# A change to a kernel

A Trainium2 kernel in raw Bass. Each change is traced through the code before it is run; then its result is given, and at the end why.

## The inputs

From the reference program:

~~~python
kernel_name = 'mk_recurrent_d1_jaxref_r4_19575c'
_drawn_inputs = setup_inputs
def setup_inputs(seed: int=0):
    np.random.seed(seed)
    _w = jnp.asarray
    def _L0_attn_setup():
        import jax, jax.numpy as jnp
        import numpy as np
        def soft_clamp(x, lo, hi, sharpness):
            c = (hi + lo) / 2.0
            r = (hi - lo) / 2.0
            xn = (x - c) / (r + 1e-08)
            return jnp.tanh(xn * sharpness) / sharpness * r + c
        key = jax.random.key(seed)
        ks = jax.random.split(key, 7)
        B, L, D, N = (2, 512, 256, 16)
        x = jax.random.normal(ks[0], (B, L, D), dtype=jnp.float32)
        Wdt = jax.random.normal(ks[1], (D, D), dtype=jnp.float32) * 0.02
        bdt = jnp.full((D,), -2.0, dtype=jnp.float32)
        WB = jax.random.normal(ks[2], (N, D), dtype=jnp.float32) * (1.0 / np.sqrt(D))
        WC = jax.random.normal(ks[3], (N, D), dtype=jnp.float32) * (1.0 / np.sqrt(D))
        A_log = jax.random.normal(ks[4], (D, N), dtype=jnp.float32) * 0.1
        Dp = jnp.full((D,), 0.1, dtype=jnp.float32)
        return {'x': x, 'Wdt': Wdt, 'bdt': bdt, 'WB': WB, 'WC': WC, 'A_log': A_log, 'Dp': Dp}
    _L0_attn_in = _L0_attn_setup()
    def _L0_ffn_setup():
        import jax, jax.numpy as jnp
        import numpy as np
        import math
        N_EXP = 8
        TOP_K = 2
        CAPACITY_FACTOR = 1.25
        def _capacity(num_tokens):
            cap = math.floor(TOP_K * CAPACITY_FACTOR * num_tokens / N_EXP)
            cap += cap % 2
            return int(cap)
        key = jax.random.key(seed)
        k1, k2, k3, k4 = jax.random.split(key, 4)
        B, C, d = (4, 256, 256)
        x = jax.random.normal(k1, (B, C, d), dtype=jnp.float32)
        w_g = jax.random.normal(k2, (d, N_EXP), dtype=jnp.float32) * 0.02
        c_fc = jax.random.normal(k3, (N_EXP, d, 4 * d), dtype=jnp.float32) * 0.02
        c_proj = jax.random.normal(k4, (N_EXP, 4 * d, d), dtype=jnp.float32) * 0.02
        return {'x': x, 'w_g': w_g, 'c_fc': c_fc, 'c_proj': c_proj}
    _L0_ffn_in = _L0_ffn_setup()
    _d = {'L0_attn_x': _L0_attn_in['x'], 'L0_attn_Wdt': _L0_attn_in['Wdt'], 'L0_attn_bdt': _L0_attn_in['bdt'], 'L0_attn_WB': _L0_attn_in['WB'], 'L0_attn_WC': _L0_attn_in['WC'], 'L0_attn_A_log': _L0_attn_in['A_log'], 'L0_attn_Dp': _L0_attn_in['Dp'], 'L0_ffn_w_g': _L0_ffn_in['w_g'], 'L0_ffn_c_fc': _L0_ffn_in['c_fc'], 'L0_ffn_c_proj': _L0_ffn_in['c_proj']}
    _x0 = _d['L0_attn_x']
    _d['L0_attn_x'] = jax.random.normal(jax.random.fold_in(jax.random.key(seed), 1), (4, 1024, 256), dtype=_x0.dtype)
    del _x0
    return _d
def setup_inputs(seed=0):
    import zlib
    import numpy as np
    out = dict(_drawn_inputs(seed))
    spreads = {'L0_attn_bdt': (-2.0, 0.6), 'L0_attn_Dp': (0.10000000149011612, 0.6)}
    factors = {'L0_attn_Wdt': 8.0, 'L0_attn_A_log': 8.0}
    for name, (base, spread) in spreads.items():
        noise = np.random.default_rng([zlib.crc32(name.encode()), seed]).standard_normal(out[name].shape)
        drawn = base * np.exp(spread * noise) if base else spread * noise
        out[name] = jnp.asarray(drawn.astype(out[name].dtype))
    for name, factor in factors.items():
        out[name] = (out[name] * factor).astype(out[name].dtype)
    return out
~~~

## The kernel

This version passes the check below. Parts that the changes do not touch are left out, as marked.

~~~python
from contextlib import ExitStack
import concourse.bass as bass
from concourse import mybir
NB, NT, D, NS = 4, 1024, 256, 16
NE, CAP, FF = 8, 1280, 1024
P = 128
DH = D // P
TOK = NB * NT
TILES = TOK // P
CH = NT // P
HALF = 64
NHALF = NT // HALF
BLK = 16
NBLK = NT // BLK
BPB = P // BLK
QUAD = 4
RING = 2 * BLK
SLOTS = NE * CAP
TS = 256
TPE = CAP // TS
PADROWS = 2 * TS
TRASH = SLOTS + PADROWS
XE_ROWS = TRASH + 2 * TOK
YPAD = 2 * BLK
FC = FF // P
CLAMP = 20.0
DT_LO, DT_HI, SHARP = 0.001, 0.1, 0.5
DT_C, DT_R = (DT_HI + DT_LO) / 2, (DT_HI - DT_LO) / 2
WIN = 2 * BLK - 1
NG = NB * DH
CONSTS = 20
def build(nc, x, wdtT, bdt, wb, wc, a_log, dpar, w_g, c_fc, c_proj, out):
    f32, bf16, i32 = mybir.dt.float32, mybir.dt.bfloat16, mybir.dt.int32
    ALU, ACT, AX = mybir.AluOpType, mybir.ActivationFunctionType, mybir.AxisListType
    ctx = ExitStack()
    with ctx:
        def sb(name, shape, dt=f32):
            return ctx.enter_context(nc.sbuf_tensor(name, shape, dt))
        def sem(name):
            return ctx.enter_context(nc.semaphore(name))
        xe = nc.dram_tensor("xe", (XE_ROWS, D), f32, kind="Internal").ap()
        ye = nc.dram_tensor("ye", (SLOTS, D), f32, kind="Internal").ap()
        feed = nc.dram_tensor("feed", (NHALF + 1, P, 2, NB * DH * HALF), f32, kind="Internal").ap()
        dx = nc.dram_tensor("dx", (NT + YPAD, NB, D), f32, kind="Internal").ap()
        ys = nc.dram_tensor("ys", (NT + YPAD, NB, D), f32, kind="Internal").ap()
# ... lines 46 to 51 left out
        pick = sb("pick", [P, BLK, P])
# ... lines 53 to 61 left out
        ARENA = 40704
        arena = sb("arena", [P, ARENA])
        at = [0]
        def take(n):
            at[0] += n
            assert at[0] <= ARENA, at[0]
            return arena[:, at[0] - n:at[0]]
        SD = NB * DH * HALF
        tanhb = take(2 * P * HALF).rearrange("p (f s t) -> p f s t", f=2, t=HALF)
        stage = take(2 * 2 * SD).rearrange("p (f w s) -> p f w s", f=2, w=2)
        da = take(RING * P).rearrange("p (t d) -> p t d", d=P)
# ... lines 73 to 75 left out
        xt = take(DH * TS).rearrange("p (k s) -> p k s", k=DH)
        hid = take(FC * TS).rearrange("p (k s) -> p k s", k=FC)
        xrow = take(2 * D).rearrange("p (c d) -> p c d", c=2)
        yrow = take(2 * D).rearrange("p (c d) -> p c d", c=2)
        wf = sb("wf", [P, DH, FF])
        wp = sb("wp", [P, FC, D])
        yx = take(2 * P).rearrange("p (w d) -> p w d", w=2)
        dxt = take(P)
        vv = take(P)
        junk = take(2 * P).rearrange("p (f d) -> p f d", f=2)
# ... lines 86 to 93 left out
        at2 = [0]
        def lay(n):
            at2[0] += n
            assert at2[0] <= ARENA, at2[0]
            return arena[:, at2[0] - n:at2[0]]
# ... lines 99 to 115 left out
        JT = TILES
# ... lines 117 to 139 left out
        def end(n):
            at3[0] += n
            assert at3[0] <= ARENA, at3[0]
            return arena[:, at3[0] - n:at3[0]]
        GR = 4
# ... lines 145 to 151 left out
        ps = [ctx.enter_context(nc.psum_tensor(f"ps{i}", [P, 512], f32)) for i in range(8)]
# ... lines 153 to 200 left out
        s_ready = sem("s_ready")
        ac_ready = sem("ac_ready")
        ta_ps = sem("ta_ps")
        exp_done = sem("exp_done")
        tu_ps = sem("tu_ps")
        u_done = sem("u_done")
        be_stage = sem("be_stage")
        tanh_done = sem("tanh_done")
        stage_in = sem("stage_in")
        cs_ready = sem("cs_ready")
        win_ready = sem("win_ready")
        y_done = sem("y_done")
        y_sb = sem("y_sb")
        x0_ps = sem("x0_ps")
        y_out = sem("y_out")
        dx_in = sem("dx_in")
        xrow_in = sem("xrow_in")
        xt_tp = sem("xt_tp")
        xt_in = sem("xt_in")
        mm1_ps = sem("mm1_ps")
        gelu_done = sem("gelu_done")
        mm2_ps = sem("mm2_ps")
        ye_sb = sem("ye_sb")
        ye_out = sem("ye_out")
        wf_in = sem("wf_in")
        wp_in = sem("wp_in")
# ... lines 227 to 238 left out
        out_tok = out.rearrange("b (i p) d -> p b i d", p=P)
        work = []
        for i in range(TPE):
            work += [("up", i, j, 4) for j in range(FC // 2)] + [("turn", i, 0, 4)] + [("down", i, c, 8) for c in range(2)]
        total = sum(w[3] for w in work)
        by_block, n = [[] for _ in range(BPB)], 0
        for w in work:
            by_block[min(BPB - 1, n * BPB // total)].append(w)
            n += w[3]
        block = ctx.enter_context(nc.Block())
        @block.sync
        def _(sp):
# ... lines 251 to 255 left out
            sp.dma_start(wg_sb, w_g.rearrange("(k p) m -> p k m", p=P)).then_inc(ld_w, 16)
            sp.dma_start(bdt_sb, bdt.rearrange("(k p) -> p k", p=P), allow_slow_non_contiguous=True).then_inc(ld_v, 16)
            sp.dma_start(alog.rearrange("p (k n) -> p k n", k=DH), a_log.rearrange("(k p) n -> p k n", p=P)).then_inc(ld_v, 16)
            sp.dma_start(dpb, dpar.rearrange("(a d) -> a d", a=1).broadcast_to([P, D])).then_inc(ld_v, 16)
# ... lines 260 to 267 left out
            for i in range(CH):
                sp.wait_ge(fst_ready, i + 1)
                for h in range(2):
                    sp.dma_start(feed[2 * i + h], fst[:, i % 2, h, :, :]).then_inc(fst_done[i % 2], 16)
            sp.dma_start(feed[NHALF], fst[:, 1, 1, :, :]).then_inc(fst_done[0], 16)
            sp.wait_ge(fst_done[0], 16 * (CH + 1))
            sp.wait_ge(fst_done[1], 16 * CH)
# ... lines 275 to 279 left out
            sp.sem_inc(ye_out, 1)
            sp.dma_start(stage[:, 0, :, :], feed[0]).then_inc(stage_in, 16)
            sp.dma_start(xrow, xe[0:TS, :].rearrange("(c p) d -> p c d", p=P)).then_inc(xrow_in, 16)
            sp.wait_ge(xt_tp, 1)
            sp.dma_start(xrow, xe[TS:2 * TS, :].rearrange("(c p) d -> p c d", p=P)).then_inc(xrow_in, 16)
            def load_dx(n, at):
                sp.wait_ge(y_done, n + 1)
                sp.dma_start(dxt, dx[at, :, :].rearrange("t b (k d) -> (t b k) d", k=DH)).then_inc(dx_in, 16)
            def store_y(n, at):
                sp.wait_ge(y_sb, n + 2)
                sp.dma_start(ys[at, :, :].rearrange("t b (k d) -> (t b k) d", k=DH), yx[:, 0, :]).then_inc(y_out, 16)
            with sp.Fori(0, CH) as m:
                sp.wait_ge(mm1_ps, m * (TPE * FC // 2) + 1)
                sp.dma_start(wf[:, :, :], c_fc[bass.ds(m, 1), :, :].rearrange("e (k p) f -> p (e k) f", p=P)).then_inc(wf_in, 16)
                sp.wait_ge(mm2_ps, m * (TPE * 2) + 1)
                sp.dma_start(wp[:, :, :], c_proj[bass.ds(m, 1), :, :].rearrange("e (k p) d -> p (e k) d", p=P)).then_inc(wp_in, 16)
                for g in range(BPB):
                    if g % 4 == 0:
                        f = g // 4
                        sp.wait_ge(tanh_done, m * 2 + f + 1)
                        sp.dma_start(stage[:, 1 - f, :, :].rearrange("p w s -> p (w s)"),
                                     feed[bass.ds(m * 2 + f + 1, 1), :, :, :].rearrange("h p w s -> p (h w s)")).then_inc(stage_in, 16)
                    load_dx(m * BPB + g, bass.ds(m * P + g * BLK, BLK))
                    for kind, i, j, _ in by_block[g]:
                        if kind == "turn":
                            sp.wait_ge(xt_tp, m * TPE + i + 2)
                            sp.dma_start(xrow, xe[bass.ds(m * CAP + (i + 2) * TS, TS), :]
                                         .rearrange("(c p) d -> p c d", p=P)).then_inc(xrow_in, 16)
                        if kind == "down" and j == 1:
                            sp.wait_ge(ye_sb, m * TPE + i + 2)
                            sp.dma_start(ye[bass.ds(m * CAP + i * TS, TS), :]
                                         .rearrange("(c p) d -> p c d", p=P), yrow).then_inc(ye_out, 16)
                    store_y(m * BPB + g, bass.ds(m * P + g * BLK, BLK))
            for n in range(NBLK, NBLK + 2):
                load_dx(n, slice(n * BLK, (n + 1) * BLK))
                store_y(n, slice(n * BLK, (n + 1) * BLK))
            sp.wait_ge(tanh_done, NHALF + 1)
            sp.wait_ge(ta_ps, NT // QUAD + 1)
            sp.wait_ge(y_out, 16 * (NBLK + 2) + 1)
            for i in range(CH):
                if i >= 2:
# ... lines 321 to 330 left out
            sp.wait_ge(padz, 16 * (NB + 1))
            sp.wait_ge(ye_out, 16 * NE * TPE + 1)
        @block.gpsimd
        def _(pool):
            g = nc.gpsimd
            n = [0]
            def made(ins):
                n[0] += 1
                ins.then_inc(consts, 1)
# ... lines 340 to 377 left out
            pool.wait_ge(route_ready, 1)
            pool.wait_ge(xn_ready, CH)
            for b in range(NB):
                for i in range(CH):
                    for k in range(2):
                        g.indirect_dma_start(
                            out=xe, out_offset=bass.IndirectOffsetOnAxis(ap=dst_i[:, k, b * CH + i:b * CH + i + 1], axis=0),
                            in_=xnat[:, b, i, :], in_offset=None,
                            bounds_check=XE_ROWS - 1, oob_is_err=True).then_inc(scat_done, 16)
            pool.wait_ge(scat_done, 16 * 2 * TILES)
            pool.sem_inc(loop_go, 1)
            pool.wait_ge(loop_go, 5)
            g.memset(win, 0.0).then_inc(init_win, 1)
            g.memset(sv, 1.0).then_inc(init_win, 1)
            pool.wait_ge(init_win, 2)
            pool.sem_inc(win_ready, 1)
            pool.sem_inc(s_ready, BLK)
            def scale_of(slot, count):
                pool.wait_ge(m_ready, count)
                g.tensor_tensor(sv[:, slot, 1:2], mx, neghalf[:, 0:1], ALU.pow).then_inc(s_ready, 1)
            def windows(half, ccols, count, blk):
                pool.wait_ge(s_ready, count)
                g.tensor_tensor(cs, ccols, sv[:, half * BLK:(half + 1) * BLK, 1], ALU.mult).then_inc(cs_ready, 1)
                pool.wait_ge(cs_ready, blk)
                pool.wait_ge(y_done, blk + 1)
                g.tensor_tensor(win[:, :, BLK - 1, :], cs.unsqueeze(2).broadcast_to([P, BLK, NG]),
                                winmask[:, :].unsqueeze(1).broadcast_to([P, BLK, NG]), ALU.mult).then_inc(win_ready, 1)
# ... lines 405 to 409 left out
            scale_of(RING - 1, NT + 1 + BLK)
            windows(1, ccol[:, NT:NT + BLK], NT + 1 + BLK, NBLK + 1)
            pool.wait_ge(ye_out, 16 * NE * TPE + 1)
            pool.wait_ge(tanh_done, NHALF + 1)
            pool.wait_ge(ta_ps, NT // QUAD + 1)
            for i in range(CH):
                if i >= 2:
                    pool.wait_ge(f_ready, NB * (i - 1))
                for b in range(NB):
                    for k, to in enumerate((g0, g1)):
                        g.indirect_dma_start(
                            out=to[:, i % 2, b, :], out_offset=None, in_=ye,
                            in_offset=bass.IndirectOffsetOnAxis(ap=src_i[:, k, b * CH + i:b * CH + i + 1], axis=0),
                            bounds_check=SLOTS - 1, oob_is_err=True).then_inc(fin_g[i % 2], 16)
        @block.vector
        def _(dve):
            v = nc.vector
            links = [0]
            def link(ins):
                links[0] += 1
                ins.then_inc(stat_chain, 1)
                dve.wait_ge(stat_chain, links[0])
            mvt = mv[:, :, :].rearrange("p (b i) s -> p b i s", b=NB)
            def statistics(i):
                dve.wait_ge(ld_x[i], 16)
                for b in range(NB):
                    last = v.bn_stats(out=stats[:, i % 2, b, :], in_=xnat[:, b, i, :])
                link(last)
                for b in range(NB):
                    last = v.bn_aggr(out=mvt[:, b, i, :], in_=stats[:, i % 2, b, :])
                link(last)
                v.tensor_scalar(vare[:, i, :], mvt[:, :, i, 1], 1e-5, None, ALU.add).then_inc(stat_ready, 1)
            def normalize(i):
                dve.wait_ge(rstd_ready, i + 1)
                for b in range(NB):
                    j = b * CH + i
                    last = v.tensor_scalar(xnat[:, b, i, :], xnat[:, b, i, :], mv[:, j, 0:1], rstd[:, j:j + 1],
                                           ALU.subtract, ALU.mult)
                last.then_inc(xn_ready, 1)
                dve.wait_ge(xn_ready, i + 1)
                if i >= 2:
                    dve.wait_ge(dx_done[i % 2], 16 * (i // 2))
                v.tensor_tensor(dxn[:, i % 2, :, :], xnat[:, :, i, :], dpb.unsqueeze(1).broadcast_to([P, NB, D]),
                                ALU.mult).then_inc(dxn_ready, 1)
# ... lines 454 to 469 left out
            def hop(ins):
                hops[0] += 1
                ins.then_inc(rt_chain, 1)
                dve.wait_ge(rt_chain, hops[0])
# ... lines 474 to 547 left out
            with dve.Fori(0, NT // RING) as r:
                for k in range(RING):
                    before = (k - 1) % RING
                    now = r * RING + (k + 1 + BLK)
                    dve.wait_ge(h_ready, now)
                    if k % QUAD == 0:
                        dve.wait_ge(exp_done, r * (RING // QUAD) + (k // QUAD + 3))
                    v.tensor_tensor(vv, hr[:, before, :], da[:, k, :], ALU.mult).then_inc(v_ready, 1)
                    dve.wait_ge(q_ready, now)
                    v.tensor_scalar(mx, qv, 1.0, None, ALU.max).then_inc(m_ready, 1)
                    dve.wait_ge(v_ready, now)
                    if k % QUAD == 0:
                        dve.wait_ge(u_done, r * (RING // QUAD) + (k // QUAD + 2))
                    v.tensor_tensor_reduce(out=junk[:, 0, :], in0=vv, in1=ur[:, k, :], scale=2.0, scalar=0.0,
                                           op0=ALU.mult, op1=ALU.add, accum_out=ac[:, 1:2])
# ... lines 563 to 569 left out
                    if k % BLK == 0:
                        dve.wait_ge(y_done, r * 2 + (k // BLK + 2))
                        dve.wait_ge(be_stage, r * 2 + (k // BLK + 1))
                    v.scalar_tensor_tensor(hr[:, k, :], vv, sv[:, before, 1:2], ur[:, k, :], ALU.mult, ALU.add)\
                        .then_inc(h_ready, 1)
# ... lines 575 to 578 left out
            dve.wait_ge(q_ready, NT + 1 + BLK)
            v.tensor_scalar(mx, qv, 1.0, None, ALU.max).then_inc(m_ready, 1)
            def last_product(i):
                f = i % 2
                dve.wait_ge(silu_done, i + 1)
                dve.wait_ge(fin_x[f], 16 * (i // 2 + 1))
                dve.wait_ge(fin_y[f], 16 * (i // 2 + 1))
                v.tensor_tensor(sl[:, f], sl[:, f], yl[:, f], ALU.mult).then_inc(f_mul, 1)
                dve.wait_ge(f_mul, i + 1)
                if i >= 2:
                    dve.wait_ge(o_out[f], 16 * (i // 2))
                v.tensor_tensor(ol[:, f], sl[:, f], xl[:, f], ALU.add).then_inc(o_ready, 1)
# ... lines 591 to 606 left out
        def _(act):
            a = nc.scalar
            links = [0]
            def link(ins):
                links[0] += 1
                ins.then_inc(act_chain, 1)
                act.wait_ge(act_chain, links[0])
# ... lines 614 to 634 left out
            act.wait_ge(gap_ready, 1)
            a.activation(pw[:, 3, :], pw[:, 0, :], ACT.Exp).then_inc(gap_exp, 1)
            for i in range(CH):
                act.wait_ge(sp_ready, i + 1)
                a.activation(spl[:, i], spl[:, i], ACT.Tanh, bias=dtbias[:, :], scale=SHARP / (DT_R + 1e-8)).then_inc(th_ready, 1)
            for i in range(CH):
                act.wait_ge(fst_ready, i + 1)
# ... lines 642 to 649 left out
            act.wait_ge(sq_ready, CH)
            act.sem_inc(loop_go, 1)
            act.wait_ge(loop_go, 5)
            act.sem_inc(exp_done, 2)
            act.sem_inc(u_done, 1)
            act.sem_inc(gelu_done, 2)
            act.sem_inc(ye_sb, 1)
            def tanh_ops(f, first, count):
                src = stage[:, f, 0, :].rearrange("p (b k t) -> p b k t", b=NB, k=DH)
                dst = tanhb[:, f, :, :].rearrange("p (b k n) t -> p b k n t", b=NB, k=DH)
                for c in range(first, first + count):
                    k, n_ = divmod(c, NS)
                    last = a.activation(dst[:, :, k, n_, :], src[:, :, k, :], ACT.Tanh, scale=a16[:, c:c + 1])
                return last
            act.wait_ge(a_ready, 1)
            act.wait_ge(stage_in, 16)
            tanh_ops(0, 0, DH * NS).then_inc(tanh_done, 1)
            act.wait_ge(x0_ps, 1)
            a.activation(yx[:, 1, :], ps[3][:, P:2 * P], ACT.Copy).then_inc(y_sb, 1)
            act.wait_ge(xt_tp, 1)
            a.activation(xt.rearrange("p k s -> p (k s)"), ps[6][:, :], ACT.Copy).then_inc(xt_in, 1)
            def y_out_of_psum(n):
                act.wait_ge(y_done, n + 2)
                act.wait_ge(y_out, n * 16 + 1)
                a.activation(yx.rearrange("p w d -> p (w d)"), ps[3][:, 0:2 * P], ACT.Copy).then_inc(y_sb, 1)
            with act.Fori(0, CH) as m:
                for g in range(BPB):
                    half = g % 2
                    act.wait_ge(q_ready, m * P + (g * BLK + 1))
                    a.activation(ring_be[:, half * BLK:(half + 1) * BLK, :], be[:, bass.ds(m * P + g * BLK, BLK), :],
                                 ACT.Copy).then_inc(be_stage, 1)
                    act.wait_ge(be_stage, m * BPB + (g + 1))
                    for q in range(BLK // QUAD):
                        t = half * BLK + q * QUAD
                        quads = m * (P // QUAD) + (g * (BLK // QUAD) + q)
                        act.wait_ge(ta_ps, quads + 2)
                        a.activation(da[:, t:t + QUAD, :].rearrange("p t d -> p (t d)"), ps[q % 2][:, :], ACT.Exp, scale=16.0)\
                            .then_inc(exp_done, 1)
                        act.wait_ge(tu_ps, quads + 1)
                        for j in range(QUAD):
                            last = a.activation(ur[:, t + j, :], ps[2][:, j * P:(j + 1) * P], ACT.Copy,
                                                scale=ring_be[:, t + j, 0:1])
                        last.then_inc(u_done, 1)
                    y_out_of_psum(m * BPB + g)
                    for kind, i, j, _ in by_block[g]:
                        if kind == "up":
                            if j == 0:
                                act.wait_ge(mm2_ps, m * (TPE * 2) + (i * 2 + 1))
                            act.wait_ge(mm1_ps, m * (TPE * FC // 2) + (i * FC // 2 + j + 2))
                            a.activation(hid[:, 2 * j:2 * j + 2, :].rearrange("p c s -> p (c s)"), ps[4 + j % 2][:, :],
                                         ACT.Gelu).then_inc(gelu_done, 1)
                        elif kind == "turn":
                            act.wait_ge(xt_tp, m * TPE + (i + 2))
                            a.activation(xt.rearrange("p k s -> p (k s)"), ps[6][:, :], ACT.Copy).then_inc(xt_in, 1)
                        elif j == 1:
                            act.wait_ge(mm2_ps, m * (TPE * 2) + (i * 2 + 3))
                            act.wait_ge(ye_out, m * (16 * TPE) + (i * 16 + 1))
                            a.activation(yrow.rearrange("p c d -> p (c d)"), ps[7][:, :], ACT.Copy).then_inc(ye_sb, 1)
                    f = g // 4
                    if g % 4 == 0:
                        act.wait_ge(stage_in, m * 32 + (16 * (f + 2)))
                        act.wait_ge(ta_ps, m * (P // QUAD) + (f * (HALF // QUAD) + 1))
                    last = tanh_ops(1 - f, 8 * (g % 4), 8)
                    if g % 4 == 3:
                        last.then_inc(tanh_done, 1)
            for n in range(NBLK, NBLK + 2):
                y_out_of_psum(n)
            for i in range(CH):
                act.wait_ge(f_ready, NB * (i + 1))
# ... lines 719 to 722 left out
        def _(pe):
# ... lines 724 to 759 left out
            t.matmul(ps[7][:, :], lows, flat, start=True, stop=True)
            t.matmul(ps[6][:, :], ones[:, :], flat, start=True, stop=True).then_inc(rank_ps, 1)
            for i in range(CH):
                pe.wait_ge(sq_ready, i + 1)
# ... lines 764 to 769 left out
                pe.wait_ge(sqb_ready, i + 1)
                t.matmul(ps[5][:, P:2 * P], bsum[:, :], sqb, start=True, stop=True).then_inc(e_ps, 1)
            pe.wait_ge(e_ps, CH)
            pe.sem_inc(loop_go, 1)
# ... lines 774 to 777 left out
            pe.sem_inc(ta_ps, 1)
            def turn_rows(n):
                for k in range(DH):
                    for c in range(2):
                        last = t.transpose(ps[6][:, k * TS + c * P:k * TS + (c + 1) * P], xrow[:, c, k * P:(k + 1) * P], ident[:, :])
                return last
            pe.wait_ge(xrow_in, 16)
            turn_rows(0).then_inc(xt_tp, 1)
            def turn_inputs(f, block_):
                c = block_ * P
                return t.transpose(ps[3][:, P:2 * P], stage[:, f, 1, c:c + P], ident[:, :])
            pe.wait_ge(stage_in, 16)
            turn_inputs(0, 0).then_inc(x0_ps, 1)
            def output(n, count):
                pe.wait_ge(win_ready, n + 1)
                pe.wait_ge(h_ready, count)
                pe.wait_ge(dx_in, (n + 1) * 16)
                pe.wait_ge(y_sb, n + 1)
            def output_products(half, following):
                if following is not None:
                    turn_inputs(*following)
                t.matmul(ps[3][:, 0:P], ident[:, :], dxt, start=True, stop=False)
                for j in range(BLK):
                    last = t.matmul(ps[3][:, 0:P], win[:, j, BLK - 1 - j:2 * BLK - 1 - j, :].rearrange("p c g -> p (c g)"), hr[:, half * BLK + j, :],
                                    start=False, stop=j == BLK - 1)
                last.then_inc(y_done, 1)
            pe.wait_ge(h_ready, BLK + 1)
            with pe.Fori(0, CH) as m:
                for g in range(BPB):
                    f = g // 4
                    if g % 4 == 0:
                        pe.wait_ge(tanh_done, m * 2 + (f + 1))
                        pe.wait_ge(stage_in, m * 32 + 16 * (f + 1))
                    for q in range(BLK // QUAD):
                        quads = m * (P // QUAD) + (g * (BLK // QUAD) + q)
                        pe.wait_ge(exp_done, quads + 1)
                        for j in range(QUAD):
                            s = (g % 4) * BLK + q * QUAD + j
                            last = t.transpose(ps[q % 2][:, j * P:(j + 1) * P], tanhb[:, f, :, s], ident[:, :])
                        last.then_inc(ta_ps, 1)
                        pe.wait_ge(u_done, quads + 1)
                        if q == 0:
                            pe.wait_ge(y_sb, m * BPB + (g + 1))
                        for j in range(QUAD):
                            last = t.matmul(ps[2][:, j * P:(j + 1) * P], pick[:, q * QUAD + j, :], yx[:, 1, :], start=True, stop=True)
                        last.then_inc(tu_ps, 1)
                    output(m * BPB + g, m * P + (g * BLK + 1))
                    if g % 4 == 3:
                        pe.wait_ge(stage_in, m * 32 + 16 * (f + 2))
                    output_products(g % 2, ((g + 1) // 4 % 2, (g + 1) % 4))
                    for kind, i, j, _ in by_block[g]:
                        if kind == "up":
                            if j == 0:
                                if i == 0:
                                    pe.wait_ge(wf_in, m * 16 + 16)
                                pe.wait_ge(xt_in, m * TPE + (i + 1))
                            pe.wait_ge(gelu_done, m * (TPE * FC // 2) + (i * FC // 2 + j + 1))
                            for c in range(2):
                                for k in range(DH):
                                    last = t.matmul(ps[4 + j % 2][:, c * TS:(c + 1) * TS],
                                                    wf[:, k, (2 * j + c) * P:(2 * j + c + 1) * P], xt[:, k, :],
                                                    start=k == 0, stop=k == DH - 1)
                            last.then_inc(mm1_ps, 1)
                        elif kind == "turn":
                            pe.wait_ge(xrow_in, m * (16 * TPE) + 16 * (i + 2))
                            turn_rows(i + 1).then_inc(xt_tp, 1)
                        else:
                            if j == 0:
                                if i == 0:
                                    pe.wait_ge(wp_in, m * 16 + 16)
                                pe.wait_ge(gelu_done, m * (TPE * FC // 2) + ((i + 1) * FC // 2 + 2))
                                pe.wait_ge(ye_sb, m * TPE + (i + 1))
                            for k in range(FC):
                                last = t.matmul(ps[7][:, j * D:(j + 1) * D], hid[:, k, j * P:(j + 1) * P], wp[:, k, :],
                                                start=k == 0, stop=k == FC - 1)
                            last.then_inc(mm2_ps, 1)
            for n in range(NBLK, NBLK + 2):
                output(n, (n - 1) * BLK + BLK + 1)
                output_products(n % 2, None)
def kernel(**inputs):
    import numpy as _np
    import concourse.bacc as _bacc
    from concourse import mybir as _mybir
    from concourse.bass_utils import run_bass_kernel_spmd as _run
    def state_columns(w):
        wt = _np.transpose(w)
        return _np.ascontiguousarray(_np.concatenate([wt] * DH, axis=1))
    laid = {
        "x": inputs["L0_attn_x"],
        "wdtT": _np.ascontiguousarray(_np.transpose(inputs["L0_attn_Wdt"])),
        "bdt": inputs["L0_attn_bdt"],
        "wb": state_columns(inputs["L0_attn_WB"]),
        "wc": state_columns(inputs["L0_attn_WC"]),
        "a_log": inputs["L0_attn_A_log"],
        "dpar": inputs["L0_attn_Dp"],
        "w_g": inputs["L0_ffn_w_g"],
        "c_fc": inputs["L0_ffn_c_fc"],
        "c_proj": inputs["L0_ffn_c_proj"],
    }
    nc = _bacc.Bacc("TRN2", target_bir_lowering=False, num_devices=1)
    arrays, args = {}, []
    for name, a in laid.items():
        a = _np.ascontiguousarray(a)
        arrays[f"in_{name}"] = a
        args.append(nc.dram_tensor(f"in_{name}", a.shape, _mybir.dt.from_np(a.dtype), kind="ExternalInput").ap())
    out = nc.dram_tensor("out_0", (NB, NT, D), _mybir.dt.float32, kind="ExternalOutput").ap()
    build(nc, *args, out)
    r = _run(nc, [arrays], core_ids=[0])
    return r.results[0]["out_0"]
~~~

## The check

Each version is built for the chip and then run in the instruction-level simulator with its race detector on. The run must end, and the outputs must be finite and agree with the reference within bounds. A version can fail by a data race, a semaphore race, a deadlock, NaN or inf, wrong values, a read of memory that it has not written, or a refusal by the build. The simulator fills memory that was never written with NaN and refuses most reads of bytes that still belong to an earlier tile. The race detector takes semaphore waits and drains, with what follows from them, as order. Queue order serves between TensorE's matmuls and transposes, except in the row-tile case below; on another engine it does not order a compute instruction's write after an earlier compute instruction's read, whatever the distance. It also counts as data races, when nothing orders them, two engines on one PSUM bank and 32-partition quadrant, reads included; two matmuls from different row tiles of one tiling mode into one bank and quadrant; and two Pool instructions in which different Q7 cores both read or both write the same 16 partitions, the cores being counted from each operand's start partition. A wait on an engine's compute instruction covers its earlier compute instructions. Most reads of SBUF or PSUM bytes last written under another tensor's name are refused, padding included.

## Change 1, to the kernel above

~~~diff
--- before.py
+++ after.py
@@ -14,6 +14,7 @@
 NBLK = NT // BLK
 BPB = P // BLK
 QUAD = 4
+QPB = BLK // QUAD
 RING = 2 * BLK
 SLOTS = NE * CAP
 TS = 256
@@ -79,7 +80,8 @@
         yrow = take(2 * D).rearrange("p (c d) -> p c d", c=2)
         wf = sb("wf", [P, DH, FF])
         wp = sb("wp", [P, FC, D])
-        yx = take(2 * P).rearrange("p (w d) -> p w d", w=2)
+        ysb = take(P)
+        xin = take(P)
         dxt = take(P)
         vv = take(P)
         junk = take(2 * P).rearrange("p (f d) -> p f d", f=2)
@@ -201,7 +203,7 @@
         s_ready = sem("s_ready")
         ac_ready = sem("ac_ready")
         ta_ps = sem("ta_ps")
-        exp_done = sem("exp_done")
+        da_done = sem("da_done")
         tu_ps = sem("tu_ps")
         u_done = sem("u_done")
         be_stage = sem("be_stage")
@@ -211,7 +213,9 @@
         win_ready = sem("win_ready")
         y_done = sem("y_done")
         y_sb = sem("y_sb")
-        x0_ps = sem("x0_ps")
+        x_ps = sem("x_ps")
+        x_sb = sem("x_sb")
+        decay_ready = sem("decay_ready")
         y_out = sem("y_out")
         dx_in = sem("dx_in")
         xrow_in = sem("xrow_in")
@@ -239,11 +243,11 @@
         out_tok = out.rearrange("b (i p) d -> p b i d", p=P)
         work = []
         for i in range(TPE):
-            work += [("up", i, j, 4) for j in range(FC // 2)] + [("turn", i, 0, 4)] + [("down", i, c, 8) for c in range(2)]
+            work += [("up", i, j, 4) for j in range(FC // 2)] + [("turn", i, 0, 1)] + [("down", i, c, 8) for c in range(2)]
         total = sum(w[3] for w in work)
-        by_block, n = [[] for _ in range(BPB)], 0
+        by_quad, n = [[] for _ in range(P // QUAD)], 0
         for w in work:
-            by_block[min(BPB - 1, n * BPB // total)].append(w)
+            by_quad[min(P // QUAD - 1, (n + w[3] // 2) * (P // QUAD) // total)].append(w)
             n += w[3]
         block = ctx.enter_context(nc.Block())
         @block.sync
@@ -286,8 +290,17 @@
                 sp.wait_ge(y_done, n + 1)
                 sp.dma_start(dxt, dx[at, :, :].rearrange("t b (k d) -> (t b k) d", k=DH)).then_inc(dx_in, 16)
             def store_y(n, at):
-                sp.wait_ge(y_sb, n + 2)
-                sp.dma_start(ys[at, :, :].rearrange("t b (k d) -> (t b k) d", k=DH), yx[:, 0, :]).then_inc(y_out, 16)
+                sp.wait_ge(y_sb, n + 1)
+                sp.dma_start(ys[at, :, :].rearrange("t b (k d) -> (t b k) d", k=DH), ysb).then_inc(y_out, 16)
+            def experts_rows(m, kind, i, j):
+                if kind == "turn":
+                    sp.wait_ge(xt_tp, m * TPE + i + 2)
+                    sp.dma_start(xrow, xe[bass.ds(m * CAP + (i + 2) * TS, TS), :]
+                                 .rearrange("(c p) d -> p c d", p=P)).then_inc(xrow_in, 16)
+                if kind == "down" and j == 1:
+                    sp.wait_ge(ye_sb, m * TPE + i + 2)
+                    sp.dma_start(ye[bass.ds(m * CAP + i * TS, TS), :]
+                                 .rearrange("(c p) d -> p c d", p=P), yrow).then_inc(ye_out, 16)
             with sp.Fori(0, CH) as m:
                 sp.wait_ge(mm1_ps, m * (TPE * FC // 2) + 1)
                 sp.dma_start(wf[:, :, :], c_fc[bass.ds(m, 1), :, :].rearrange("e (k p) f -> p (e k) f", p=P)).then_inc(wf_in, 16)
@@ -300,16 +313,11 @@
                         sp.dma_start(stage[:, 1 - f, :, :].rearrange("p w s -> p (w s)"),
                                      feed[bass.ds(m * 2 + f + 1, 1), :, :, :].rearrange("h p w s -> p (h w s)")).then_inc(stage_in, 16)
                     load_dx(m * BPB + g, bass.ds(m * P + g * BLK, BLK))
-                    for kind, i, j, _ in by_block[g]:
-                        if kind == "turn":
-                            sp.wait_ge(xt_tp, m * TPE + i + 2)
-                            sp.dma_start(xrow, xe[bass.ds(m * CAP + (i + 2) * TS, TS), :]
-                                         .rearrange("(c p) d -> p c d", p=P)).then_inc(xrow_in, 16)
-                        if kind == "down" and j == 1:
-                            sp.wait_ge(ye_sb, m * TPE + i + 2)
-                            sp.dma_start(ye[bass.ds(m * CAP + i * TS, TS), :]
-                                         .rearrange("(c p) d -> p c d", p=P), yrow).then_inc(ye_out, 16)
+                    for kind, i, j, _ in sum(by_quad[g * QPB:g * QPB + 2], []):
+                        experts_rows(m, kind, i, j)
                     store_y(m * BPB + g, bass.ds(m * P + g * BLK, BLK))
+                    for kind, i, j, _ in sum(by_quad[g * QPB + 2:(g + 1) * QPB], []):
+                        experts_rows(m, kind, i, j)
             for n in range(NBLK, NBLK + 2):
                 load_dx(n, slice(n * BLK, (n + 1) * BLK))
                 store_y(n, slice(n * BLK, (n + 1) * BLK))
@@ -551,7 +559,7 @@
                     now = r * RING + (k + 1 + BLK)
                     dve.wait_ge(h_ready, now)
                     if k % QUAD == 0:
-                        dve.wait_ge(exp_done, r * (RING // QUAD) + (k // QUAD + 3))
+                        dve.wait_ge(da_done, r * (RING // QUAD) + (k // QUAD + 3))
                     v.tensor_tensor(vv, hr[:, before, :], da[:, k, :], ALU.mult).then_inc(v_ready, 1)
                     dve.wait_ge(q_ready, now)
                     v.tensor_scalar(mx, qv, 1.0, None, ALU.max).then_inc(m_ready, 1)
@@ -650,7 +658,7 @@
             act.wait_ge(sq_ready, CH)
             act.sem_inc(loop_go, 1)
             act.wait_ge(loop_go, 5)
-            act.sem_inc(exp_done, 2)
+            act.sem_inc(da_done, 2)
             act.sem_inc(u_done, 1)
             act.sem_inc(gelu_done, 2)
             act.sem_inc(ye_sb, 1)
@@ -661,57 +669,71 @@
                     k, n_ = divmod(c, NS)
                     last = a.activation(dst[:, :, k, n_, :], src[:, :, k, :], ACT.Tanh, scale=a16[:, c:c + 1])
                 return last
+            def decay_ops(f):
+                for c in range(4):
+                    flat = tanhb[:, f, c * 32:(c + 1) * 32, :].rearrange("p s t -> p (s t)")
+                    last = a.activation(flat, flat, ACT.Exp, scale=16.0)
+                return last
             act.wait_ge(a_ready, 1)
             act.wait_ge(stage_in, 16)
             tanh_ops(0, 0, DH * NS).then_inc(tanh_done, 1)
-            act.wait_ge(x0_ps, 1)
-            a.activation(yx[:, 1, :], ps[3][:, P:2 * P], ACT.Copy).then_inc(y_sb, 1)
+            act.wait_ge(tanh_done, 1)
+            decay_ops(0).then_inc(decay_ready, 1)
             act.wait_ge(xt_tp, 1)
             a.activation(xt.rearrange("p k s -> p (k s)"), ps[6][:, :], ACT.Copy).then_inc(xt_in, 1)
+            def inputs_out_of_psum(n):
+                act.wait_ge(x_ps, n + 1)
+                a.activation(xin, ps[3][:, P:2 * P], ACT.Copy).then_inc(x_sb, 1)
+            inputs_out_of_psum(0)
             def y_out_of_psum(n):
                 act.wait_ge(y_done, n + 2)
                 act.wait_ge(y_out, n * 16 + 1)
-                a.activation(yx.rearrange("p w d -> p (w d)"), ps[3][:, 0:2 * P], ACT.Copy).then_inc(y_sb, 1)
+                a.activation(ysb, ps[3][:, 0:P], ACT.Copy).then_inc(y_sb, 1)
             with act.Fori(0, CH) as m:
                 for g in range(BPB):
-                    half = g % 2
+                    half, f = g % 2, g // 4
                     act.wait_ge(q_ready, m * P + (g * BLK + 1))
                     a.activation(ring_be[:, half * BLK:(half + 1) * BLK, :], be[:, bass.ds(m * P + g * BLK, BLK), :],
                                  ACT.Copy).then_inc(be_stage, 1)
-                    act.wait_ge(be_stage, m * BPB + (g + 1))
-                    for q in range(BLK // QUAD):
+                    for q in range(QPB):
                         t = half * BLK + q * QUAD
-                        quads = m * (P // QUAD) + (g * (BLK // QUAD) + q)
+                        quads = m * (P // QUAD) + (g * QPB + q)
                         act.wait_ge(ta_ps, quads + 2)
-                        a.activation(da[:, t:t + QUAD, :].rearrange("p t d -> p (t d)"), ps[q % 2][:, :], ACT.Exp, scale=16.0)\
-                            .then_inc(exp_done, 1)
+                        a.activation(da[:, t:t + QUAD, :].rearrange("p t d -> p (t d)"), ps[q % 2][:, :], ACT.Copy)\
+                            .then_inc(da_done, 1)
+                        if q == 0:
+                            act.wait_ge(be_stage, m * BPB + (g + 1))
                         act.wait_ge(tu_ps, quads + 1)
                         for j in range(QUAD):
                             last = a.activation(ur[:, t + j, :], ps[2][:, j * P:(j + 1) * P], ACT.Copy,
                                                 scale=ring_be[:, t + j, 0:1])
                         last.then_inc(u_done, 1)
-                    y_out_of_psum(m * BPB + g)
-                    for kind, i, j, _ in by_block[g]:
-                        if kind == "up":
-                            if j == 0:
-                                act.wait_ge(mm2_ps, m * (TPE * 2) + (i * 2 + 1))
-                            act.wait_ge(mm1_ps, m * (TPE * FC // 2) + (i * FC // 2 + j + 2))
-                            a.activation(hid[:, 2 * j:2 * j + 2, :].rearrange("p c s -> p (c s)"), ps[4 + j % 2][:, :],
-                                         ACT.Gelu).then_inc(gelu_done, 1)
-                        elif kind == "turn":
-                            act.wait_ge(xt_tp, m * TPE + (i + 2))
-                            a.activation(xt.rearrange("p k s -> p (k s)"), ps[6][:, :], ACT.Copy).then_inc(xt_in, 1)
-                        elif j == 1:
-                            act.wait_ge(mm2_ps, m * (TPE * 2) + (i * 2 + 3))
-                            act.wait_ge(ye_out, m * (16 * TPE) + (i * 16 + 1))
-                            a.activation(yrow.rearrange("p c d -> p (c d)"), ps[7][:, :], ACT.Copy).then_inc(ye_sb, 1)
-                    f = g // 4
-                    if g % 4 == 0:
-                        act.wait_ge(stage_in, m * 32 + (16 * (f + 2)))
-                        act.wait_ge(ta_ps, m * (P // QUAD) + (f * (HALF // QUAD) + 1))
-                    last = tanh_ops(1 - f, 8 * (g % 4), 8)
+                        if q == 1:
+                            y_out_of_psum(m * BPB + g)
+                        for kind, i, j, _ in by_quad[g * QPB + q]:
+                            if kind == "up":
+                                if j == 0:
+                                    act.wait_ge(mm2_ps, m * (TPE * 2) + (i * 2 + 1))
+                                act.wait_ge(mm1_ps, m * (TPE * FC // 2) + (i * FC // 2 + j + 2))
+                                a.activation(hid[:, 2 * j:2 * j + 2, :].rearrange("p c s -> p (c s)"), ps[4 + j % 2][:, :],
+                                             ACT.Gelu).then_inc(gelu_done, 1)
+                            elif kind == "turn":
+                                act.wait_ge(xt_tp, m * TPE + (i + 2))
+                                a.activation(xt.rearrange("p k s -> p (k s)"), ps[6][:, :], ACT.Copy).then_inc(xt_in, 1)
+                            elif j == 1:
+                                act.wait_ge(mm2_ps, m * (TPE * 2) + (i * 2 + 3))
+                                act.wait_ge(ye_out, m * (16 * TPE) + (i * 16 + 1))
+                                a.activation(yrow.rearrange("p c d -> p (c d)"), ps[7][:, :], ACT.Copy).then_inc(ye_sb, 1)
+                        if q == QPB - 1:
+                            inputs_out_of_psum(m * BPB + (g + 1))
+                        if g % 4 == 0 and q == 0:
+                            act.wait_ge(stage_in, m * 32 + (16 * (f + 2)))
+                            act.wait_ge(ta_ps, m * (P // QUAD) + (f * (HALF // QUAD) + 1))
+                        last = tanh_ops(1 - f, 2 * (QPB * (g % 4) + q), 2)
                     if g % 4 == 3:
                         last.then_inc(tanh_done, 1)
+                        act.wait_ge(tanh_done, m * 2 + (f + 2))
+                        decay_ops(1 - f).then_inc(decay_ready, 1)
             for n in range(NBLK, NBLK + 2):
                 y_out_of_psum(n)
             for i in range(CH):
@@ -787,15 +809,11 @@
                 c = block_ * P
                 return t.transpose(ps[3][:, P:2 * P], stage[:, f, 1, c:c + P], ident[:, :])
             pe.wait_ge(stage_in, 16)
-            turn_inputs(0, 0).then_inc(x0_ps, 1)
-            def output(n, count):
+            turn_inputs(0, 0).then_inc(x_ps, 1)
+            def output(n, count, half):
                 pe.wait_ge(win_ready, n + 1)
                 pe.wait_ge(h_ready, count)
                 pe.wait_ge(dx_in, (n + 1) * 16)
-                pe.wait_ge(y_sb, n + 1)
-            def output_products(half, following):
-                if following is not None:
-                    turn_inputs(*following)
                 t.matmul(ps[3][:, 0:P], ident[:, :], dxt, start=True, stop=False)
                 for j in range(BLK):
                     last = t.matmul(ps[3][:, 0:P], win[:, j, BLK - 1 - j:2 * BLK - 1 - j, :].rearrange("p c g -> p (c g)"), hr[:, half * BLK + j, :],
@@ -806,54 +824,56 @@
                 for g in range(BPB):
                     f = g // 4
                     if g % 4 == 0:
-                        pe.wait_ge(tanh_done, m * 2 + (f + 1))
-                        pe.wait_ge(stage_in, m * 32 + 16 * (f + 1))
-                    for q in range(BLK // QUAD):
-                        quads = m * (P // QUAD) + (g * (BLK // QUAD) + q)
-                        pe.wait_ge(exp_done, quads + 1)
+                        pe.wait_ge(decay_ready, m * 2 + (f + 1))
+                    pe.wait_ge(x_sb, m * BPB + (g + 1))
+                    for q in range(QPB):
+                        quads = m * (P // QUAD) + (g * QPB + q)
+                        pe.wait_ge(da_done, quads + 1)
                         for j in range(QUAD):
                             s = (g % 4) * BLK + q * QUAD + j
                             last = t.transpose(ps[q % 2][:, j * P:(j + 1) * P], tanhb[:, f, :, s], ident[:, :])
                         last.then_inc(ta_ps, 1)
                         pe.wait_ge(u_done, quads + 1)
-                        if q == 0:
-                            pe.wait_ge(y_sb, m * BPB + (g + 1))
                         for j in range(QUAD):
-                            last = t.matmul(ps[2][:, j * P:(j + 1) * P], pick[:, q * QUAD + j, :], yx[:, 1, :], start=True, stop=True)
+                            last = t.matmul(ps[2][:, j * P:(j + 1) * P], pick[:, q * QUAD + j, :], xin, start=True, stop=True)
                         last.then_inc(tu_ps, 1)
-                    output(m * BPB + g, m * P + (g * BLK + 1))
+                        if q == 1:
+                            output(m * BPB + g, m * P + (g * BLK + 1), g % 2)
+                        for kind, i, j, _ in by_quad[g * QPB + q]:
+                            if kind == "up":
+                                if j == 0:
+                                    if i == 0:
+                                        pe.wait_ge(wf_in, m * 16 + 16)
+                                    pe.wait_ge(xt_in, m * TPE + (i + 1))
+                                pe.wait_ge(gelu_done, m * (TPE * FC // 2) + (i * FC // 2 + j + 1))
+                                for c in range(2):
+                                    for k in range(DH):
+                                        last = t.matmul(ps[4 + j % 2][:, c * TS:(c + 1) * TS],
+                                                        wf[:, k, (2 * j + c) * P:(2 * j + c + 1) * P], xt[:, k, :],
+                                                        start=k == 0, stop=k == DH - 1)
+                                last.then_inc(mm1_ps, 1)
+                            elif kind == "turn":
+                                pe.wait_ge(xrow_in, m * (16 * TPE) + 16 * (i + 2))
+                                turn_rows(i + 1).then_inc(xt_tp, 1)
+                            else:
+                                if j == 0:
+                                    if i == 0:
+                                        pe.wait_ge(wp_in, m * 16 + 16)
+                                    pe.wait_ge(gelu_done, m * (TPE * FC // 2) + ((i + 1) * FC // 2 + 2))
+                                    pe.wait_ge(ye_sb, m * TPE + (i + 1))
+                                for k in range(FC):
+                                    last = t.matmul(ps[7][:, j * D:(j + 1) * D], hid[:, k, j * P:(j + 1) * P], wp[:, k, :],
+                                                    start=k == 0, stop=k == FC - 1)
+                                last.then_inc(mm2_ps, 1)
+                    pe.wait_ge(y_sb, m * BPB + (g + 1))
                     if g % 4 == 3:
                         pe.wait_ge(stage_in, m * 32 + 16 * (f + 2))
-                    output_products(g % 2, ((g + 1) // 4 % 2, (g + 1) % 4))
-                    for kind, i, j, _ in by_block[g]:
-                        if kind == "up":
-                            if j == 0:
-                                if i == 0:
-                                    pe.wait_ge(wf_in, m * 16 + 16)
-                                pe.wait_ge(xt_in, m * TPE + (i + 1))
-                            pe.wait_ge(gelu_done, m * (TPE * FC // 2) + (i * FC // 2 + j + 1))
-                            for c in range(2):
-                                for k in range(DH):
-                                    last = t.matmul(ps[4 + j % 2][:, c * TS:(c + 1) * TS],
-                                                    wf[:, k, (2 * j + c) * P:(2 * j + c + 1) * P], xt[:, k, :],
-                                                    start=k == 0, stop=k == DH - 1)
-                            last.then_inc(mm1_ps, 1)
-                        elif kind == "turn":
-                            pe.wait_ge(xrow_in, m * (16 * TPE) + 16 * (i + 2))
-                            turn_rows(i + 1).then_inc(xt_tp, 1)
-                        else:
-                            if j == 0:
-                                if i == 0:
-                                    pe.wait_ge(wp_in, m * 16 + 16)
-                                pe.wait_ge(gelu_done, m * (TPE * FC // 2) + ((i + 1) * FC // 2 + 2))
-                                pe.wait_ge(ye_sb, m * TPE + (i + 1))
-                            for k in range(FC):
-                                last = t.matmul(ps[7][:, j * D:(j + 1) * D], hid[:, k, j * P:(j + 1) * P], wp[:, k, :],
-                                                start=k == 0, stop=k == FC - 1)
-                            last.then_inc(mm2_ps, 1)
+                    turn_inputs((g + 1) // 4 % 2, (g + 1) % 4).then_inc(x_ps, 1)
+            pe.wait_ge(x_sb, NBLK + 1)
             for n in range(NBLK, NBLK + 2):
-                output(n, (n - 1) * BLK + BLK + 1)
-                output_products(n % 2, None)
+                if n > NBLK:
+                    pe.wait_ge(y_sb, n)
+                output(n, (n - 1) * BLK + BLK + 1, n % 2)
 def kernel(**inputs):
     import numpy as _np
     import concourse.bacc as _bacc
~~~

### Trace

1. The diff, hunk by hunk:
   - `QPB = BLK // QUAD` = 4 is added.
   - `yx` (2*P words) becomes `ysb` and `xin`, P words each.
   - `exp_done` becomes `da_done`, `x0_ps` becomes `x_ps`, and `x_sb` and `decay_ready` are new.
   - Expert work is dealt by quad (`by_quad`), with the turn's weight 1.
   - SP: `store_y` waits `y_sb` n+1, and the expert rows are split around it.
   - DVE: waits `da_done`.
   - ACT: `decay_ops` takes Exp in place on `tanhb`; `da` becomes a Copy from PSUM; `ysb` and `xin` are copied from ps[3] separately; the `be_stage` wait moves down; `tanh_ops` runs in twos.
   - PE: `output` moves to q == 1, `turn_inputs` to the end of the block, the experts into the quads, and the waits change.

2. Space and new names. `take(P)` twice equals `take(2 * P)`, so every later offset stands. `ysb` is written by ACT before `store_y` reads it (`y_sb` n+1). `xin` is written by `inputs_out_of_psum(0)` before PE's `x_sb` wait of 1.

3. Work dealing. Total = 5*(16+1+16) = 165. The midpoints for i=0 are 2, 6, 10, 14, 16, 21, 29, giving quads 0, 1, 1, 2, 3, 4, 5. The last down has n=157: 161*32//165 = 31. The order is monotone, so no item is dropped or swapped.

4. Could `da`/ps[0], ps[1] collide? `da_done` starts at 2. Quad n on PE waits n+1, which is the copy of quad n-2, the same bank. ACT waits `ta_ps` n+2, with an initial 1, so transpose n. For quad 0: 1 and 2; for quad 255: 256 and 257. Likewise `u_done` n+1 against ps[2]. Each bank alternates under a wait.

5. ps[3]. Block g: PE waits `x_sb` g+1, so ACT's read of the inputs half is over before `output` writes that bank. Before `turn_inputs`, PE waits `y_sb` g+1; ACT's y copy of block g makes exactly g+1, as the old x0 increment is gone. At the tail: `x_sb` 65 before output(64), `y_sb` 65 before output(65). The accumulation group runs without a transpose inside it, so its bits are not cleared midway. This bank is ordered throughout.

6. `xin` overwritten while PE still reads it? ACT's write for block g+1 follows `x_ps` g+2, carried by a transpose after all four quads' pick matmuls. The Trainium skill says matmuls complete in program order, so the reads are over.

7. `stage`. SP reloads half 1-f at `tanh_done` 2m+f+1. The previous half's last increment on ACT comes after `inputs_out_of_psum` at q == 3, thus after the `turn_inputs` of the next half's first block, and PE's older reads of that stage half lie before it. The removed PE `stage_in` wait at g%4==0 is covered by the wait of 16*(f+2) at the previous g%4==3. For half 0 the preloop wait of 16 stands.

8. Deadlock from the earlier `output`? output(g) needs `h_ready` 16g+1; with the initial 17 this is scan step 16(g-1)-1. `win_ready` g+1 needs the scale made at step 16(g-1), whose `da` and `ur` are from quads of block g-1, already done. `dx_in` needs SP at load_dx(g), which waits output(g-1). SP then takes experts of quads 0 and 1, which PE and ACT reach after output(g) and y copy g. ACT at q == 3 waits `x_ps` g+2; PE reaches it needing `y_sb` from q == 1 and, at g%4==3, a load that SP issued at g%4==0. No cycle appears. At m=7, g=7, `stage_in` needs 272 = 17 loads, and 17 are issued.

9. `tanhb` in the loop. tanh_ops(1-f) starts after `ta_ps` 32m+16f+1, i.e. all reads of that half. decay_ops(1-f) waits `tanh_done` 2m+f+2, and the count after 1 + (2m+f+1) increments is that. PE waits `decay_ready` 2m+f+1. At m=0, f=0 that is 1, from the first decay; at m=7, f=1 it is 16. The values agree: exp(16*tanh) is taken before the transpose rather than after.

10. The last decay. At m=7, g=7 (f=1), ACT raises `tanh_done` to 17 and then runs `decay_ops(1 - f)` = decay_ops(0): four Exp instructions reading and writing `tanhb[:, 0]`, the first 8192 words of `arena` (it is the first `take`). This raises `decay_ready` to 17, which nobody awaits. Does the end phase, which reuses the arena through `end`, wait for it?

11. SP's end phase: `tanh_done` 17, `ta_ps` 257, `y_out` 16*66+1. The last of these needs store_y(65), which waits `y_sb` 66 from an ACT instruction after decay, so SP is covered.

12. Pool's end phase: `ye_out` 16*40+1, `tanh_done` 17, `ta_ps` 257, then indirect gathers into `g0` and `g1`. The last `ye` copy on ACT is in quad 31's experts, before the last tanh. `tanh_done` 17 is raised by the tanh before decay. `ta_ps` 257 is the last transpose. Could Pool's preceding `windows(..., NBLK + 1)` cover it? It waits `s_ready` 1041, `cs_ready` 65 and `y_done` 66, i.e. output(64). That output waits `x_sb` 65, `y_sb` 64 and data from before the decay; `x_sb` 65 is ACT's copy before the last tanh. Nothing on Pool's path follows the 17th decay. The first gathers (i < 2) have no further wait.

13. Do `g0` and `g1` lie in `tanhb[:, 0]`? Their `end` lines, and the start of `at3`, are left out. Each takes [2, NB, D] = 2048 words from the same arena. Pool's waits right before the first gathers are `tanh_done`, `ta_ps` and `ye_out`; the first and second guard `tanhb`, and the value 17 concerns the write of `tanhb[:, 0]` and the read of stage half 0. An allocator starting at 0 puts its first four 2048-word buffers inside words 0 to 8191. Overlap is strongly indicated, not proved.

14. Weighing: the loop itself closes. The remaining fault is ACT's final in-place Exp on `tanhb[:, 0]` against Pool's gather writes, with no order between them; before the change the last ACT touch there was the tanh that `tanh_done` 17 announces. The forecast is a data race, with the hidden placement of `g0` and `g1` as the doubt.

Verdict before the run: it fails with a data race (chance of passing: 20 in 100).

### Result

The version failed with a data race.

~~~text
RaceCondition: Single-core race (core 0)
WRITE(arena) without proper synchronization with prior op WRITE(arena) which is Activation instruction #2464, but this WRITE is only synchronized with Activation instructions through #2461. The current op is SDMA packets on SWDGE queue 0 (qPoolDynamic) engines 0,1,2,3,4,5,6,7,8,9,10,11,12,13,14,15 (#64 on engine 0).
Prior Instruction I-3183 : ACT Activation out=[dt.float32@arena_set+4096:[[40704, 128], [1, 2048]]] in=[dt.float32@arena_set+4096:[[40704, 128], [1, 2048]], 0, 16, 0] func=ActivationFunctionType.Exp 
Current Instruction I-817 :  PL DMACopy out=[dt.float32@arena_set+4096:[[40704, 128], [1, 256]]] in=[dt.float32@ye_set:[[256, 10240], [1, 256]], dt.int32@src_i_set:[[64, 128], [1, 1]], R[Pool_val_10239_815]] queue=qPoolDynamic mode=Copy oob_is_err=True cce_op=AluOpType.bypass single_packet=False ant_dge_precooked=False  update:S[fin_g0]+=16
~~~

## Trying a fix

Steps 12 to 14 found it: Activation #2464 is the final `decay_ops(0)`, `c` = 2, words 4096 to 6143; #2461 is the tanh raising `tanh_done` to 17. Pool's SWDGE gather writes 256 words at 4096. Pool must await `decay_ready` 17, which also covers that tanh.

~~~diff
--- before.py
+++ after.py
@@ -419,5 +419,5 @@
             windows(1, ccol[:, NT:NT + BLK], NT + 1 + BLK, NBLK + 1)
             pool.wait_ge(ye_out, 16 * NE * TPE + 1)
-            pool.wait_ge(tanh_done, NHALF + 1)
+            pool.wait_ge(decay_ready, NHALF + 1)
             pool.wait_ge(ta_ps, NT // QUAD + 1)
             for i in range(CH):
~~~

`decay_ready` receives one increment before the loop and 16 inside it, so NHALF + 1 = 17 is reachable and names the fourth Exp of the last decay. ACT reaches it without any gather, so no cycle arises. SP already stands behind a later ACT copy through `y_out`. The doubt is a hidden end-phase access on a left-out line, or a fault that this stop concealed. Chance of passing: 88 in 100.

The patched version passed the check.

The run confirms that the new wait orders the gathers after the last Exp and that the loop still ends; the patched version was not run on a chip. It cures the fault and keeps the whole change. It gives up the overlap of the first gathers with an unread decay. "Pool must await `decay_ready` 17" is too strong: waiting for `y_sb` 66 would also serve.

## Why change 1 failed

The code and the message give the rule: a wait on a compute instruction's increment covers that instruction and the engine's earlier compute instructions, not its later ones. Before the change the last ACT write to `tanhb` was the tanh itself, so Pool's old wait sufficed. A chip would be exposed too, since the Trainium skill (Trainium Architecture — The Big Picture) says engines run in parallel and synchronise only through semaphores; an Exp could overwrite gathered rows. This was not run on a chip.

The trace in hindsight. The forecast was right, and by the real cause. Step 12 decided it, with step 10. One clause of step 8 is false: in the changed loop PE reaches quad 0's experts before `output(g)`, and ACT reaches them before the y copy of block g, both of which stand at q == 1; only quad 1's experts come after. SP's quad 0 rows then wait on less than the step says, and nothing that quad 0's experts wait for comes after `output(g)`, so its finding of no deadlock stands. Step 13 rested on the left-out `end` lines for the gather buffers; the message settles that doubt, showing a gather into the same arena words as `tanhb[:, 0]`. Step 8 rested partly on Pool's left-out loop for `win_ready`; the patched version, which keeps that loop structure, ends without deadlock in the simulator. Step 11's finding that SP was already covered stands by the printed waits, and the patched version passes with SP's waits unchanged. The trace named no second fault.

To carry over. When a change adds a later read or write of a buffer, check each wait that guards reuse of those bytes: it must be ordered after the new access as well as the old one, whichever semaphore carries that order. Look above all at a last trip's extra access, which no consumer awaits.
